# Tensor-engine warm-up matmuls ahead of the first transposes, timed by the embedding gathers and the weight loads

A Trainium2 kernel in raw Bass, reviewed for correctness before it was run.

## The reference

~~~python
import numpy as np
import jax
import jax.numpy as jnp
def _softmax(x, axis=-1):
    return jax.nn.softmax(x, axis=axis)
def _gelu(x):
    return jax.nn.gelu(x, approximate=True)
def _silu(x):
    return jax.nn.silu(x)
def _sigmoid(x):
    return jax.nn.sigmoid(x)
def _layernorm(x, axis=-1, eps=1e-05):
    m = jnp.mean(x, axis=axis, keepdims=True)
    v = jnp.var(x, axis=axis, keepdims=True)
    return (x - m) / jnp.sqrt(v + eps)
def _scatter_add(tgt, idx, src, axis=0):
    return tgt.at[idx].add(src)
def _segment_sum(src, seg, n):
    return jax.ops.segment_sum(src, seg, n)
kernel_name = 'mk_dlrm_tower_d1_rec_r8_8b07ad'
def setup_inputs(seed: int=0):
    np.random.seed(seed)
    _w = jnp.asarray
    def _rec_inputs():
        import jax
        import jax.numpy as jnp
        _tk = jax.random.key(seed)
        dense_ctx = jax.random.normal(jax.random.fold_in(_tk, 190), (2048, 16), jnp.float32)
        ids = jnp.stack([jax.random.randint(jax.random.fold_in(_tk, 200 + f), (2048,), 0, v, jnp.int32) for f, v in enumerate([12500, 1250, 125000, 1000, 125000, 12500, 12500, 1250, 1250, 1000, 1000, 1000, 1000, 1250, 1250, 1000, 125000, 12500, 1250, 1250, 12500, 125000, 125000, 1000, 1250, 1000, 1000, 1000, 1000, 12500, 12500, 1000, 1000, 12500, 125000, 125000, 1250, 1000, 125000])], axis=1)
        tbl_0 = 0.05 * jax.random.normal(jax.random.fold_in(_tk, 500 + 0), (12500, 16), jnp.float32)
        tbl_1 = 0.05 * jax.random.normal(jax.random.fold_in(_tk, 500 + 1), (1250, 16), jnp.float32)
        tbl_2 = 0.05 * jax.random.normal(jax.random.fold_in(_tk, 500 + 2), (125000, 16), jnp.float32)
        tbl_3 = 0.05 * jax.random.normal(jax.random.fold_in(_tk, 500 + 3), (1000, 16), jnp.float32)
        tbl_4 = 0.05 * jax.random.normal(jax.random.fold_in(_tk, 500 + 4), (125000, 16), jnp.float32)
        tbl_5 = 0.05 * jax.random.normal(jax.random.fold_in(_tk, 500 + 5), (12500, 16), jnp.float32)
        tbl_6 = 0.05 * jax.random.normal(jax.random.fold_in(_tk, 500 + 6), (12500, 16), jnp.float32)
        tbl_7 = 0.05 * jax.random.normal(jax.random.fold_in(_tk, 500 + 7), (1250, 16), jnp.float32)
        tbl_8 = 0.05 * jax.random.normal(jax.random.fold_in(_tk, 500 + 8), (1250, 16), jnp.float32)
        tbl_9 = 0.05 * jax.random.normal(jax.random.fold_in(_tk, 500 + 9), (1000, 16), jnp.float32)
        tbl_10 = 0.05 * jax.random.normal(jax.random.fold_in(_tk, 500 + 10), (1000, 16), jnp.float32)
        tbl_11 = 0.05 * jax.random.normal(jax.random.fold_in(_tk, 500 + 11), (1000, 16), jnp.float32)
        tbl_12 = 0.05 * jax.random.normal(jax.random.fold_in(_tk, 500 + 12), (1000, 16), jnp.float32)
        tbl_13 = 0.05 * jax.random.normal(jax.random.fold_in(_tk, 500 + 13), (1250, 16), jnp.float32)
        tbl_14 = 0.05 * jax.random.normal(jax.random.fold_in(_tk, 500 + 14), (1250, 16), jnp.float32)
        tbl_15 = 0.05 * jax.random.normal(jax.random.fold_in(_tk, 500 + 15), (1000, 16), jnp.float32)
        tbl_16 = 0.05 * jax.random.normal(jax.random.fold_in(_tk, 500 + 16), (125000, 16), jnp.float32)
        tbl_17 = 0.05 * jax.random.normal(jax.random.fold_in(_tk, 500 + 17), (12500, 16), jnp.float32)
        tbl_18 = 0.05 * jax.random.normal(jax.random.fold_in(_tk, 500 + 18), (1250, 16), jnp.float32)
        tbl_19 = 0.05 * jax.random.normal(jax.random.fold_in(_tk, 500 + 19), (1250, 16), jnp.float32)
        tbl_20 = 0.05 * jax.random.normal(jax.random.fold_in(_tk, 500 + 20), (12500, 16), jnp.float32)
        tbl_21 = 0.05 * jax.random.normal(jax.random.fold_in(_tk, 500 + 21), (125000, 16), jnp.float32)
        tbl_22 = 0.05 * jax.random.normal(jax.random.fold_in(_tk, 500 + 22), (125000, 16), jnp.float32)
        tbl_23 = 0.05 * jax.random.normal(jax.random.fold_in(_tk, 500 + 23), (1000, 16), jnp.float32)
        tbl_24 = 0.05 * jax.random.normal(jax.random.fold_in(_tk, 500 + 24), (1250, 16), jnp.float32)
        tbl_25 = 0.05 * jax.random.normal(jax.random.fold_in(_tk, 500 + 25), (1000, 16), jnp.float32)
        tbl_26 = 0.05 * jax.random.normal(jax.random.fold_in(_tk, 500 + 26), (1000, 16), jnp.float32)
        tbl_27 = 0.05 * jax.random.normal(jax.random.fold_in(_tk, 500 + 27), (1000, 16), jnp.float32)
        tbl_28 = 0.05 * jax.random.normal(jax.random.fold_in(_tk, 500 + 28), (1000, 16), jnp.float32)
        tbl_29 = 0.05 * jax.random.normal(jax.random.fold_in(_tk, 500 + 29), (12500, 16), jnp.float32)
        tbl_30 = 0.05 * jax.random.normal(jax.random.fold_in(_tk, 500 + 30), (12500, 16), jnp.float32)
        tbl_31 = 0.05 * jax.random.normal(jax.random.fold_in(_tk, 500 + 31), (1000, 16), jnp.float32)
        tbl_32 = 0.05 * jax.random.normal(jax.random.fold_in(_tk, 500 + 32), (1000, 16), jnp.float32)
        tbl_33 = 0.05 * jax.random.normal(jax.random.fold_in(_tk, 500 + 33), (12500, 16), jnp.float32)
        tbl_34 = 0.05 * jax.random.normal(jax.random.fold_in(_tk, 500 + 34), (125000, 16), jnp.float32)
        tbl_35 = 0.05 * jax.random.normal(jax.random.fold_in(_tk, 500 + 35), (125000, 16), jnp.float32)
        tbl_36 = 0.05 * jax.random.normal(jax.random.fold_in(_tk, 500 + 36), (1250, 16), jnp.float32)
        tbl_37 = 0.05 * jax.random.normal(jax.random.fold_in(_tk, 500 + 37), (1000, 16), jnp.float32)
        tbl_38 = 0.05 * jax.random.normal(jax.random.fold_in(_tk, 500 + 38), (125000, 16), jnp.float32)
        _rk = jax.random.fold_in(_tk, 7)
        W_top1 = 0.0606339 * jax.random.normal(jax.random.fold_in(_tk, 801), (272, 512), jnp.float32)
        W_top2 = 0.0441942 * jax.random.normal(jax.random.fold_in(_tk, 802), (512, 256), jnp.float32)
        W_top3 = 0.0625 * jax.random.normal(jax.random.fold_in(_tk, 803), (256, 1), jnp.float32)
        b_top1 = jnp.zeros((512,), jnp.float32)
        b_top2 = jnp.zeros((256,), jnp.float32)
        return (dense_ctx, ids, tbl_0, tbl_1, tbl_2, tbl_3, tbl_4, tbl_5, tbl_6, tbl_7, tbl_8, tbl_9, tbl_10, tbl_11, tbl_12, tbl_13, tbl_14, tbl_15, tbl_16, tbl_17, tbl_18, tbl_19, tbl_20, tbl_21, tbl_22, tbl_23, tbl_24, tbl_25, tbl_26, tbl_27, tbl_28, tbl_29, tbl_30, tbl_31, tbl_32, tbl_33, tbl_34, tbl_35, tbl_36, tbl_37, tbl_38, W_top1, b_top1, W_top2, b_top2, W_top3)
    dense_ctx, ids, tbl_0, tbl_1, tbl_2, tbl_3, tbl_4, tbl_5, tbl_6, tbl_7, tbl_8, tbl_9, tbl_10, tbl_11, tbl_12, tbl_13, tbl_14, tbl_15, tbl_16, tbl_17, tbl_18, tbl_19, tbl_20, tbl_21, tbl_22, tbl_23, tbl_24, tbl_25, tbl_26, tbl_27, tbl_28, tbl_29, tbl_30, tbl_31, tbl_32, tbl_33, tbl_34, tbl_35, tbl_36, tbl_37, tbl_38, W_top1, b_top1, W_top2, b_top2, W_top3 = _rec_inputs()
    def _L0_rec_setup():
        import jax, jax.numpy as jnp
        import numpy as np
        B, F0, D = (256, 39, 16)
        LAYER_SIZES = [128, 128, 128]
        key = jax.random.key(seed)
        ks = jax.random.split(key, 1 + 2 * len(LAYER_SIZES))
        inputs = jax.random.normal(ks[0], (B, F0, D), dtype=jnp.float32)
        out = {'inputs': inputs}
        field_nums = [F0]
        for i, size in enumerate(LAYER_SIZES):
            fk = field_nums[-1]
            fan_in = F0 * fk
            scale = np.sqrt(2.0 / (fan_in + size)).astype(np.float32)
            out[f'w{i}'] = jax.random.normal(ks[1 + 2 * i], (F0, fk, size), dtype=jnp.float32) * scale
            out[f'b{i}'] = jnp.zeros((size,), dtype=jnp.float32)
            field_nums.append(size // 2)
        return out
    _L0_rec_all = _L0_rec_setup()
    _L0_rec_in = {k: v for k, v in _L0_rec_all.items() if k in ('w0', 'w1', 'w2', 'b0', 'b1', 'b2')}
    del _L0_rec_all
    return {'dense_ctx': dense_ctx, 'ids': ids, 'tbl_0': tbl_0, 'tbl_1': tbl_1, 'tbl_2': tbl_2, 'tbl_3': tbl_3, 'tbl_4': tbl_4, 'tbl_5': tbl_5, 'tbl_6': tbl_6, 'tbl_7': tbl_7, 'tbl_8': tbl_8, 'tbl_9': tbl_9, 'tbl_10': tbl_10, 'tbl_11': tbl_11, 'tbl_12': tbl_12, 'tbl_13': tbl_13, 'tbl_14': tbl_14, 'tbl_15': tbl_15, 'tbl_16': tbl_16, 'tbl_17': tbl_17, 'tbl_18': tbl_18, 'tbl_19': tbl_19, 'tbl_20': tbl_20, 'tbl_21': tbl_21, 'tbl_22': tbl_22, 'tbl_23': tbl_23, 'tbl_24': tbl_24, 'tbl_25': tbl_25, 'tbl_26': tbl_26, 'tbl_27': tbl_27, 'tbl_28': tbl_28, 'tbl_29': tbl_29, 'tbl_30': tbl_30, 'tbl_31': tbl_31, 'tbl_32': tbl_32, 'tbl_33': tbl_33, 'tbl_34': tbl_34, 'tbl_35': tbl_35, 'tbl_36': tbl_36, 'tbl_37': tbl_37, 'tbl_38': tbl_38, 'W_top1': W_top1, 'b_top1': b_top1, 'W_top2': W_top2, 'b_top2': b_top2, 'W_top3': W_top3, 'L0_rec_w0': _L0_rec_in['w0'], 'L0_rec_w1': _L0_rec_in['w1'], 'L0_rec_w2': _L0_rec_in['w2'], 'L0_rec_b0': _L0_rec_in['b0'], 'L0_rec_b1': _L0_rec_in['b1'], 'L0_rec_b2': _L0_rec_in['b2']}
def reference(dense_ctx, ids, tbl_0, tbl_1, tbl_2, tbl_3, tbl_4, tbl_5, tbl_6, tbl_7, tbl_8, tbl_9, tbl_10, tbl_11, tbl_12, tbl_13, tbl_14, tbl_15, tbl_16, tbl_17, tbl_18, tbl_19, tbl_20, tbl_21, tbl_22, tbl_23, tbl_24, tbl_25, tbl_26, tbl_27, tbl_28, tbl_29, tbl_30, tbl_31, tbl_32, tbl_33, tbl_34, tbl_35, tbl_36, tbl_37, tbl_38, W_top1, b_top1, W_top2, b_top2, W_top3, L0_rec_w0, L0_rec_w1, L0_rec_w2, L0_rec_b0, L0_rec_b1, L0_rec_b2):
    import jax
    import jax.numpy as jnp
    def _L0_rec_ref(inputs, w0, w1, w2, b0, b1, b2):
        import jax, jax.numpy as jnp
        import numpy as np
        B, F0, D = (256, 39, 16)
        LAYER_SIZES = [128, 128, 128]
        x0 = inputs
        xk = inputs
        params = [(w0, b0), (w1, b1), (w2, b2)]
        n_layers = len(params)
        direct = []
        for idx, (W, b) in enumerate(params):
            z = jnp.einsum('bhd,bkd,hks->bsd', x0, xk, W) + b[None, :, None]
            z = jax.nn.relu(z)
            if idx != n_layers - 1:
                half = z.shape[1] // 2
                xk = z[:, :half, :]
                direct.append(z[:, half:, :])
            else:
                direct.append(z)
        logit = jnp.sum(jnp.concatenate(direct, axis=1), axis=-1)
        return logit
    e = jnp.stack([tbl_0[ids[:, 0]], tbl_1[ids[:, 1]], tbl_2[ids[:, 2]], tbl_3[ids[:, 3]], tbl_4[ids[:, 4]], tbl_5[ids[:, 5]], tbl_6[ids[:, 6]], tbl_7[ids[:, 7]], tbl_8[ids[:, 8]], tbl_9[ids[:, 9]], tbl_10[ids[:, 10]], tbl_11[ids[:, 11]], tbl_12[ids[:, 12]], tbl_13[ids[:, 13]], tbl_14[ids[:, 14]], tbl_15[ids[:, 15]], tbl_16[ids[:, 16]], tbl_17[ids[:, 17]], tbl_18[ids[:, 18]], tbl_19[ids[:, 19]], tbl_20[ids[:, 20]], tbl_21[ids[:, 21]], tbl_22[ids[:, 22]], tbl_23[ids[:, 23]], tbl_24[ids[:, 24]], tbl_25[ids[:, 25]], tbl_26[ids[:, 26]], tbl_27[ids[:, 27]], tbl_28[ids[:, 28]], tbl_29[ids[:, 29]], tbl_30[ids[:, 30]], tbl_31[ids[:, 31]], tbl_32[ids[:, 32]], tbl_33[ids[:, 33]], tbl_34[ids[:, 34]], tbl_35[ids[:, 35]], tbl_36[ids[:, 36]], tbl_37[ids[:, 37]], tbl_38[ids[:, 38]]], axis=1)
    z = _L0_rec_ref(e, L0_rec_w0, L0_rec_w1, L0_rec_w2, L0_rec_b0, L0_rec_b1, L0_rec_b2)
    z = z.reshape(z.shape[0], -1)
    h = jnp.concatenate([z, dense_ctx], axis=1)
    h = jnp.maximum(h @ W_top1 + b_top1, 0.0)
    h = jnp.maximum(h @ W_top2 + b_top2, 0.0)
    y = h @ W_top3
    return y
_drawn_inputs = setup_inputs
def setup_inputs(seed=0):
    import zlib
    import numpy as np
    out = dict(_drawn_inputs(seed))
    spreads = {'b_top1': (0.0, 2.0),
     'b_top2': (0.0, 2.0),
     'L0_rec_b0': (0.0, 0.343),
     'L0_rec_b1': (0.0, 0.524),
     'L0_rec_b2': (0.0, 0.8)}
    factors = {'tbl_0': 8.0,
     'tbl_1': 8.0,
     'tbl_2': 8.0,
     'tbl_3': 8.0,
     'tbl_4': 8.0,
     'tbl_5': 8.0,
     'tbl_6': 8.0,
     'tbl_7': 8.0,
     'tbl_8': 8.0,
     'tbl_9': 8.0,
     'tbl_10': 8.0,
     'tbl_11': 8.0,
     'tbl_12': 8.0,
     'tbl_13': 8.0,
     'tbl_14': 8.0,
     'tbl_15': 8.0,
     'tbl_16': 8.0,
     'tbl_17': 8.0,
     'tbl_18': 8.0,
     'tbl_19': 8.0,
     'tbl_20': 8.0,
     'tbl_21': 8.0,
     'tbl_22': 8.0,
     'tbl_23': 8.0,
     'tbl_24': 8.0,
     'tbl_25': 8.0,
     'tbl_26': 8.0,
     'tbl_27': 8.0,
     'tbl_28': 8.0,
     'tbl_29': 8.0,
     'tbl_30': 8.0,
     'tbl_31': 8.0,
     'tbl_32': 8.0,
     'tbl_33': 8.0,
     'tbl_34': 8.0,
     'tbl_35': 8.0,
     'tbl_36': 8.0,
     'tbl_37': 8.0,
     'tbl_38': 8.0,
     'L0_rec_w0': 8.0,
     'L0_rec_w1': 6.252,
     'L0_rec_w2': 4.773,
     'dense_ctx': 8.0}
    for name, (base, spread) in spreads.items():
        noise = np.random.default_rng([zlib.crc32(name.encode()), seed]).standard_normal(out[name].shape)
        drawn = base * np.exp(spread * noise) if base else spread * noise
        out[name] = jnp.asarray(drawn.astype(out[name].dtype))
    for name, factor in factors.items():
        out[name] = (out[name] * factor).astype(out[name].dtype)
    return out
~~~

## The kernel before

This version passed the check below.

Parts that the change does not touch are left out, as marked.

~~~python
import concourse.bass as bass
from concourse import mybir
from contextlib import ExitStack
F32 = mybir.dt.float32
I32 = mybir.dt.int32
F32R = mybir.dt.float32r
ALU = mybir.AluOpType
ACT = mybir.ActivationFunctionType
AXIS = mybir.AxisListType
B, F, D, P = 2048, 39, 16, 128
S = 128
HALF = S // 2
GROUPS = B // P
CHUNKS = 4
CB = P // CHUNKS
N = CB * D
DIAG = 3
T0 = 7
R0 = DIAG * F
R0_LAST = 2 * F
TX = 20
WRAP = 20
COLS = B * D
QUAD = 4
RING = 4
SL0, SLX = -(-T0 // QUAD), TX // QUAD
SLC = SL0 + 2 * SLX
L0_FIRST = range(0, T0, QUAD)
FIRST_TILE = (0, 4, 16, 8, 12)
V, G = "VectorE", "GpSimd"
SPLITS = {0: [(0, 0, 2, V), (0, 2, 2, V)],
          1: [(0, 0, 2, V), (1, 0, 2, V), (2, 0, 2, G), (2, 3, 1, V), (3, 0, 2, V), (4, 0, 2, V)],
          2: [(0, 0, 2, G), (1, 0, 2, G), (2, 0, 2, G), (2, 3, 1, G), (3, 0, 2, G), (4, 0, 2, G)]}
EARLY = {1: 5, 2: 4}
def splits_in(n, k):
    return [s for s in SPLITS[n] if s[0] == k]
BEHIND = {1: False, 2: True}
assert all(splits_in(n, k) for n in (1, 2) for k in range(5))
SPLITS_C = sum(len(SPLITS[n]) for n in SPLITS)
def lows(n, engine):
    return sum(who == engine for _, _, _, who in SPLITS[n])
LOWS_C = {who: sum(lows(n, who) for n in SPLITS) for who in (V, G)}
COPIES_C = lows(1, V) + lows(2, V)
assert lows(0, G) == 0
GATHERS_AHEAD = 14
GATHERS_FIRST = [range(14, 26), range(26, F), range(0, 10), range(10, 20)]
GATHERS_AT = [range(20, 30), range(30, F), range(0, 10), range(10, 20)]
SPREAD_PAIRS = (16, 17, 18, 19, 12, 13, 14, 15)
COPIED_PAIRS = 12
SPREAD_EARLY = 3
PARTS = 6
PLACES, tile = {}, 0
for n in (1, 0, 2):
    PLACES[n] = []
    for _, _, m, _ in SPLITS[n]:
        PLACES[n].append(tile % PARTS)
        tile += m if m > 1 else 0
assert all(place + m <= PARTS for n in SPLITS for (_, _, m, _), place in zip(SPLITS[n], PLACES[n]))
SPLIT_TILES = {n: [(FIRST_TILE if n else L0_FIRST)[k] + at + i
                   for k, at, m, _ in SPLITS[n] for i in range(m) if m > 1] for n in SPLITS}
PLAIN_TILES = {n: [t for t in range(TX - 1 if n else T0) if t not in SPLIT_TILES[n]] for n in SPLITS}
W_ORDER = (1, 2, 0)
W_SPLITS = {n: len(SPLIT_TILES[n]) + (n > 0) for n in SPLITS}
X0_DIAG_DMAS, X0_PAIRS_DMAS, ST_DMAS = 2 * DIAG, 3, 2
RAW_DMAS, WEIGHT_DMAS, TOP_FIRST_DMAS, TOP_DMAS = 2, 3, 5, 7
H1, H2, DENSE = 512, 256, 16
DENSE_ROWS = 2 * 32 + DENSE
BT2, WT3 = 3 + H1 // P, 3 + (H1 + H2) // P
COLUMNS = WT3 + H2 // P
NB = 512
assert CB < NB < B and all(k == 0 for k, _, _, _ in SPLITS[0])
def top_order():
    steps, last = [], B // NB - 1
    for n in range(B // NB):
        steps += [("h1", n, m) for m in range(H1 // P)]
        if n > 1:
            steps.insert(len(steps) + 1 - H1 // P, ("y", n - 2, 0))
        if n > 0:
            steps += [("h2", n - 1, m) for m in range(H2 // P)]
    steps += [("h2", last, 0), ("y", last - 1, 0), ("h2", last, 1), ("y", last, 0)]
    return steps
TOP_ORDER = top_order()
TOP_STEPS = len(TOP_ORDER)
TOP_PLAIN = 2
TOP_SPLITS = ["w1a", "w1b", (1, 0), (1, 1), "w2"]
TOP_SPLITS_AHEAD = len(TOP_SPLITS)
TOP_SPLITS += [(n, j) for n in range(2, B // NB) for j in range(2)]
def step_of(kind, n, m):
    return TOP_ORDER.index((kind, n, m)) + 1
def build(nc, tables, ids, dense_t, w0f, w0s, w1, w2, small, wt1, wt1c, wt2, out):
    xt = nc.dram_tensor("x0_transposed", [F + WRAP, COLS], F32, kind="Internal").ap()
    sums = nc.dram_tensor("sums", [2, P, B], F32, kind="Internal").ap()
    ctx = ExitStack()
    with ctx:
        def sb(name, shape, dt=F32):
            return ctx.enter_context(nc.sbuf_tensor(name, shape, dt))
        def ps(name):
            return ctx.enter_context(nc.psum_tensor(name, [P, N], F32))
        def sem(name):
            return ctx.enter_context(nc.semaphore(name))
        x0_diag = sb("x0_diag", [P, T0 + 1, N])
        hi_parts = sb("hi_parts", [P, PARTS, N], F32R)
        lo_parts = sb("lo_parts", [P, PARTS, N], F32R)
        half_parts = sb("half_parts", [P, N], F32R)
        logit01 = sb("logit01", [P, NB])
        logit2 = sb("logit2", [P, NB])
        idx = sb("idx", [P, F], I32)
        emb = sb("emb", [P, F * D])
        ident = sb("ident", [F, F + WRAP])
        rows0 = sb("rows0", [F, N])
        by_diag = sb("by_diag", [F, T0 + 1, R0])
        by_pair = sb("by_pair", [F, F + 1 - 2 * COPIED_PAIRS, HALF])
        w_plain = [sb(f"w{n}_plain", [P, len(PLAIN_TILES[n]), S]) for n in SPLITS]
        w_hi = [sb(f"w{n}_hi", [P, W_SPLITS[n], S], F32R) for n in SPLITS]
        w_lo = [sb(f"w{n}_lo", [P, W_SPLITS[n], S], F32R) for n in SPLITS]
        columns = sb("columns", [P, COLUMNS])
        with ExitStack() as chunks_only:
            x0_pairs = [chunks_only.enter_context(nc.sbuf_tensor(f"x0_pairs{i}", [P, TX, N], F32))
                        for i in (1, 0)][::-1]
            prod = chunks_only.enter_context(nc.sbuf_tensor("prod", [P, RING, QUAD, N], F32))
        top_parts = sb("top_parts", [P, TX, N], F32R)
        sb("x0_pairs0_held", [P, TX, N])
        h1_split = sb("h1_split", [P, RING, QUAD, N], F32R)
        b0_sb, b1_sb, b2_sb = (columns[:, i:i + 1] for i in range(3))
        bt1_sb, bt2_sb, wt3_sb = (columns[:, i:j] for i, j in ((3, BT2), (BT2, WT3), (WT3, COLUMNS)))
        def early_part(first, tiles):
            return x0_pairs[1][:, first:first + 4, :].rearrange("p a n -> p (a n)")[:, 0:tiles * S]
        w0_raw, w0_swapped = early_part(0, T0)[0:R0], early_part(4, T0)[0:R0]
        w_raw = [w0_raw[:, 0:W_SPLITS[0] * S], early_part(8, W_SPLITS[1]), early_part(12, W_SPLITS[2])]
        def top_part(first, n):
            return x0_pairs[0][:, first:first + n, :].rearrange("p a n -> p (a n)")
        wt1a_sb, wt1b_sb, wt1c_sb = top_part(0, 1), top_part(1, 1), top_part(2, 1)[0:DENSE_ROWS]
        wt2_sb = top_part(3, 2).rearrange("p (t n) -> p t n", n=H2)
        dense_sb = top_part(5, 4)[0:DENSE_ROWS]
        h2_sb = top_part(9, 4).rearrange("p (i m n) -> p i m n", i=2, n=NB)
        y_sb = top_part(5, 4)[96:97]
        early01, early2 = top_part(17, 3), top_part(13, 3)
        window01, window2 = logit01[:, NB - P:], logit2[:, NB - P:]
        h1_sb = x0_diag[:].rearrange("p (i m) n -> p i m n", i=2)
        def split_tiles(first, n):
            return top_parts[:, first:first + n, :].rearrange("p a n -> p (a n)")
        w1_parts = [(split_tiles(j, 1), split_tiles(2 + j, 1)) for j in range(2)]
        w2_parts = (split_tiles(4, 2), split_tiles(6, 2))
        def logit_parts(n, j):
            return split_tiles(8 + 2 * (n % 2) + j, 1), split_tiles(12 + 2 * (n % 2) + j, 1)
        def h1_parts(n, m):
            return h1_split[:, n % 2, m, :], h1_split[:, 2 + n % 2, m, :]
        dense_parts = hi_parts[0:DENSE_ROWS, 0:B // N].rearrange("p t n -> p (t n)")
        wt1c_parts = half_parts[0:DENSE_ROWS]
        z = [ps("z0"), ps("z1"), ps("z2")]
        hi_copy = ctx.enter_context(nc.psum_tensor("hi_copy", [P, 2, N], F32))
        direct01 = ps("direct01")
        xk1, xk2 = ps("xk1"), ps("xk2")
        xk0 = xk2
        top = [z[0], xk1, z[1], direct01, xk2, z[2]]
        ident_zero = sem("ident_zero")
        ident_ready = sem("ident_ready")
        first_stored = sem("first_stored")
        first_pairs_in = sem("first_pairs_in")
        rows0_turned = sem("rows0_turned")
        rows0_ready = sem("rows0_ready")
        chosen_ready = sem("chosen_ready")
        spread = sem("spread")
        spread_ready = sem("spread_ready")
        swapped_in = sem("swapped_in")
        raw_in = sem("raw_in")
        w0_summed = sem("w0_summed")
        w_hi_ready = sem("w_hi_ready")
        w_split = sem("w_split")
        weights_in = sem("weights_in")
        top_first_in = sem("top_first_in")
        top_weights_in = sem("top_weights_in")
        first_idx_in = sem("first_idx_in")
        idx_in = sem("idx_in")
        waits_held = sem("waits_held")
        gathered = sem("gathered")
        xt_stored = sem("xt_stored")
        x0_diag_in = sem("x0_diag_in")
        x0_pairs_in = [sem(f"x0_pairs_in{i}") for i in range(2)]
        prod_ready = sem("prod_ready")
        hi_ready = sem("hi_ready")
        hi_copied = sem("hi_copied")
        xk0_ready = sem("xk0_ready")
        lo_ready = {V: sem("lo_vector_ready"), G: sem("lo_gpsimd_ready")}
        slot_free = sem("slot_free")
        xk_ready = [sem("xk1_ready"), sem("xk2_ready")]
        direct01_ready = sem("direct01_ready")
        direct2_ready = sem("direct2_ready")
        summed01 = sem("summed01")
        summed2 = sem("summed2")
        windows_zero = sem("windows_zero")
        window01_stored = sem("window01_stored")
        window2_stored = sem("window2_stored")
        h_ready = sem("h_ready")
        h_relu = sem("h_relu")
        top_hi_ready = sem("top_hi_ready")
        top_lo_ready = sem("top_lo_ready")
        split_hi_ready = sem("split_hi_ready")
        split_lo_ready = sem("split_lo_ready")
        h1_lo_ready = sem("h1_lo_ready")
        y_stored = sem("y_stored")
        def low_part(engine, layer, pos, at, m, place, copy, done):
            held, rows = prod[:, pos % RING], P if layer else R0
            if m == 1:
                hi = direct01[0:HALF] if copy else half_parts[0:HALF].bitcast(F32)
                engine.tensor_tensor(half_parts[0:HALF], held[0:HALF, at, :], hi,
                                     ALU.subtract).then_inc(done, 1)
            else:
                hi = (hi_copy[0:rows, 0:m, :] if copy else
                      hi_parts[0:rows, place:place + m, :].bitcast(F32))
                engine.tensor_tensor(lo_parts[0:rows, place:place + m, :], held[0:rows, at:at + m, :],
                                     hi, ALU.subtract).then_inc(done, 1)
        spread_banks = [z[1], hi_copy[:, 0, :], hi_copy[:, 1, :]]
        spread_to = ([x0_diag[0:R0, t, :] for t in range(T0)]
                     + [x0_pairs[0][:, t, :] for t in SPREAD_PAIRS])
        def chosen(first, *dims):
            rows = ident[0:F, first:]
            return bass.AP(tensor=rows.tensor, offset=rows.offset, ap=[rows.ap[0], *dims])
        pair_columns = by_pair[:].rearrange("f g h -> f (g h)")
        spread_by = ([by_diag[:, t, :] for t in range(T0)]
                     + [pair_columns[:, (t - COPIED_PAIRS) * P:(t + 1 - COPIED_PAIRS) * P]
# ... lines 222 to 227 left out
        def diag_band(engine, chunk, i):
            rows = slice(i * F, (i + 1) * F)
            shifted = bass.AP(tensor=chunk.tensor, offset=chunk[i:i + F].offset,
                              ap=[[COLS, F], [DIAG * COLS, T0], [1, N]])
            engine.dma_start(x0_diag[rows, 0:T0, :], shifted).then_inc(x0_diag_in, 16)
# ... lines 233 to 251 left out
        def _(sp):
# ... lines 253 to 256 left out
            for raw, w, first in zip(w_raw[1:], (w1, w2), plain):
                sp.dma_start(raw.rearrange("p (t s) -> p t s", s=S), w[:, first:]).then_inc(raw_in, 16)
            loads = [(w_plain[1][:], w1[:, 0:plain[0]]), (w_plain[2][:], w2[:, 0:plain[1]]),
                     (columns[:], small)]
            assert len(loads) == WEIGHT_DMAS
            for dst, src in loads:
                sp.dma_start(dst, src).then_inc(weights_in, 16)
            sums_done = sp.alloc_register("sums_done")
            slots_done = sp.alloc_register("slots_done")
            def ahead(value):
                return value if isinstance(value, int) else sp.snap(value)
            def store_group(bt):
                first = ahead(bt * (P * D))
                sp.wait_ge(gathered, 16 * F * (bt + 1))
                store_rows(sp, bt, first, slice(0, P), xt_stored)
            def first_chunk():
                sp.wait_ge(gathered, 16 * F)
                store_rows(sp, 0, 0, slice(0, CB), first_stored)
                store_rows(sp, 0, 0, slice(CB, P), xt_stored)
# ... lines 276 to 340 left out
            with sp.Fori(0, GROUPS - 1) as bt:
                group(bt, False)
            group(GROUPS - 1, True)
            sp.wait_ge(h_relu, TOP_STEPS)
            sp.dma_start(out, y_sb).then_inc(y_stored, 16)
            sp.wait_ge(y_stored, 16)
        @block.gpsimd
        def _(pool):
# ... lines 349 to 364 left out
            def gather(fields):
                for f in fields:
                    nc.gpsimd.indirect_dma_start(
                        out=emb[:, f * D:(f + 1) * D], out_offset=None, in_=tables[f],
                        in_offset=bass.IndirectOffsetOnAxis(ap=idx[:, f:f + 1], axis=0),
                    ).then_inc(gathered, 16)
            def lows_of(n, chunk, done, split, pos):
                for i, (k, at, m, who) in enumerate(SPLITS[n]):
# ... lines 373 to 379 left out
            def group(bt, fields_at):
                for c in range(CHUNKS):
# ... lines 382 to 391 left out
                    if c == 1 and len(fields_at[2]):
                        pool.wait_ge(gathered, 16 * (bt + 2) * F)
                        pool.sem_inc(waits_held, 1)
                        load_indices(bt + 2)
            start_group(0, True)
            gather(range(F))
            pool.wait_ge(gathered, 16 * F)
            load_indices(1)
            pool.wait_ge(first_stored, 16 * ST_DMAS)
# ... lines 401 to 409 left out
        def _(dve):
# ... lines 411 to 415 left out
            nc.vector.tensor_tensor(w_raw[0], w_raw[0], w0_swapped[:, 0:split], ALU.add
                                    ).then_inc(w0_summed, 1)
            nc.vector.tensor_tensor(w_plain[0][0:R0].rearrange("p t s -> p (t s)"), w0_raw[:, split:],
                                    w0_swapped[:, split:], ALU.add).then_inc(w0_summed, 1)
            for i, n in enumerate(W_ORDER):
# ... lines 421 to 525 left out
            with dve.Fori(1, GROUPS - 1) as bt:
                group(bt, False)
            group(GROUPS - 1, True)
            def low_of_split(i):
                full, hi, lo = top_split(TOP_SPLITS[i])
# ... lines 531 to 557 left out
        def _(act):
# ... lines 559 to 616 left out
                               ).then_inc(w_hi_ready, 1)
            def take_spread(items):
                for i in items:
                    rows = spread_to[i].shape[0]
                    act.wait_ge(spread, i + 1)
                    nc.scalar.copy(spread_to[i], spread_banks[i % len(spread_banks)][0:rows]
                                   ).then_inc(spread_ready, 1)
            act.wait_ge(weights_in, 16 * WEIGHT_DMAS)
            act.wait_ge(gathered, 16 * F)
            take_spread(range(0, 1))
            act.wait_ge(first_stored, 16 * ST_DMAS)
            for half in range(2):
                src = xt[half:half + 2 * COPIED_PAIRS, 0:N].rearrange(
                    "(t two) n -> t two n", two=2)[:, 0, :]
                nc.scalar.dma_start(x0_pairs[0][half * HALF:(half + 1) * HALF, 0:COPIED_PAIRS, :],
                                    src.partition_broadcast(HALF)).then_inc(first_pairs_in, 16)
            take_spread(range(1, T0))
            for (k, at, m, _), place in zip(SPLITS[0], PLACES[0]):
                act.wait_ge(prod_ready, k + 1)
                nc.scalar.copy(hi_parts[0:R0, place:place + m, :], prod[0:R0, k, at:at + m, :]
                               ).then_inc(hi_ready, 1)
            take_spread(range(T0, T0 + SPREAD_EARLY))
            hand_on(0, xk1, b0_sb, SL0)
            direct_0()
            take_spread(range(T0 + SPREAD_EARLY, len(spread_to)))
            act.wait_ge(spread_ready, len(spread_to))
            act.wait_ge(xt_stored, 16 * ST_DMAS)
            load_last_band(0, 1)
            def group(bt, last):
                before = SL0 + bt * CHUNKS * SLC
                used_by = {place + i: before - SLX + k for (k, _, m, _), place
                           in zip(SPLITS[2], PLACES[2]) if m > 1 for i in range(m)}
                for c in range(CHUNKS):
                    chunk = bt * CHUNKS + c
                    slot, pos = SL0 + chunk * SLC, SL0 + c * SLC
                    act.wait_ge(prod_ready, slot + 1)
                    if c < CHUNKS - 1:
                        load_second_half(bt, c + 1)
                    elif not last:
                        load_second_half(bt + 1, 0)
                    round_splits(1, slice(0, EARLY[1]), slot, pos, used_by, chunk)
                    direct_2(chunk, slot)
                    if not (last and c == CHUNKS - 1):
                        copy_xk0(chunk + 1)
                    round_splits(1, slice(EARLY[1], None), slot, pos, used_by, chunk)
                    slot, pos = slot + SLX, pos + SLX
                    if not (last and c == CHUNKS - 1):
                        round_splits(0, slice(0, None), slot, pos, used_by, chunk)
                        act.wait_ge(prod_ready, slot + SL0)
                    hand_on(1, xk2, b1_sb, slot)
                    nc.scalar.activation(direct01[0:HALF], z[1][HALF:P], ACT.Relu, bias=b1_sb[HALF:P]
                                         ).then_inc(direct01_ready, 1)
                    if c + 2 < CHUNKS:
                        load_last_band(bt, c + 2)
                    elif not last:
                        load_last_band(bt + 1, c + 2 - CHUNKS)
                    if last and c == CHUNKS - 1:
                        round_splits(2, slice(0, None), slot, pos, used_by, chunk)
                    else:
                        slot, pos = slot + SL0, pos + SL0
                        round_splits(2, slice(0, EARLY[2]), slot, pos, used_by, chunk)
                        hand_on(0, xk1, b0_sb, slot)
                        act.wait_ge(summed01, chunk + 2)
                        direct_0()
                        round_splits(2, slice(EARLY[2], None), slot, pos, used_by, chunk)
            with act.Fori(0, GROUPS - 1) as bt:
                group(bt, False)
            group(GROUPS - 1, True)
            act.wait_ge(top_first_in, 16 * TOP_FIRST_DMAS)
            act.wait_ge(top_weights_in, 16 * TOP_DMAS)
            act.wait_ge(prod_ready, SLC * CHUNKS * GROUPS)
            def high_of_split(i):
                full, hi, _ = top_split(TOP_SPLITS[i])
                nc.scalar.copy(hi, full).then_inc(split_hi_ready, 1)
            for i in range(TOP_SPLITS_AHEAD):
                high_of_split(i)
            act.wait_ge(slot_free, RING + SLC * CHUNKS * GROUPS)
            nc.scalar.copy(wt1c_parts, wt1c_sb).then_inc(top_hi_ready, 1)
            for n in range(B // NB):
                cols = slice(n * NB, (n + 1) * NB)
                nc.scalar.copy(dense_parts[:, cols], dense_sb[:, cols]).then_inc(top_hi_ready, 1)
                if n == 0:
                    direct_2(GROUPS * CHUNKS, SLC * CHUNKS * GROUPS)
            for step, (kind, n, m) in enumerate(TOP_ORDER):
                act.wait_ge(h_ready, step + 1)
                acc = top[step % len(top)]
                if kind == "h1":
                    nc.scalar.activation(h1_sb[:, n % 2, m, :], acc[:], ACT.Relu,
                                         bias=bt1_sb[:, m:m + 1])
                    nc.scalar.activation(h1_parts(n, m)[0], acc[:], ACT.Relu,
                                         bias=bt1_sb[:, m:m + 1]).then_inc(h_relu, 1)
                    if m == H1 // P - 1 and n + 2 < B // NB:
                        if n + 2 == B // NB - 1:
                            act.wait_ge(summed01, GROUPS * CHUNKS + 1)
                            act.wait_ge(summed2, GROUPS * CHUNKS + 2)
                        for j in range(2):
                            high_of_split(TOP_SPLITS.index((n + 2, j)))
                elif kind == "h2":
                    nc.scalar.activation(h2_sb[:, n % 2, m, :], acc[:], ACT.Relu,
                                         bias=bt2_sb[:, m:m + 1]).then_inc(h_relu, 1)
                else:
                    nc.scalar.copy(y_sb[:, n * NB:(n + 1) * NB], acc[0:1, :]).then_inc(h_relu, 1)
        @block.tensor
        def _(pe):
            def plain_part(n, t, i, held, first, last):
                rows = P if n else R0_LAST if t + i == T0 - 1 else R0
                w = w_plain[n][0:rows, PLAIN_TILES[n].index(t + i), :]
                return nc.tensor.matmul(z[n][:], w, held[0:rows, i, :], start=first, stop=last)
            def split_part(n, t, s, place, lows, first, last):
                _, at, m, who = s
                hi, lo = w_hi[n], w_lo[n]
                pe.wait_ge(lo_ready[who], lows[who] + 1)
                if m == 1:
                    terms = [(lo[:, W_SPLITS[n] - 1, :], half_parts[:]),
                             (hi[:, W_SPLITS[n] - 1, :], half_parts[:])]
                else:
                    terms = []
                    for i in range(m):
                        j = SPLIT_TILES[n].index(t + at + i)
                        rows = P if n else R0
                        p_hi, p_lo = hi_parts[0:rows, place + i, :], lo_parts[0:rows, place + i, :]
                        w_h, w_l = hi[0:rows, j, :], lo[0:rows, j, :]
                        terms += [(w_l, p_hi), (w_h, p_lo), (w_h, p_hi)]
                for i, (w, x) in enumerate(terms):
                    ins = nc.tensor.matmul(z[n][:], w, x, start=(first and i == 0),
                                           stop=(last and i == len(terms) - 1))
                return ins
            def split_parts(n, k, lows):
                for s, place in zip(SPLITS[n], PLACES[n]):
                    if s[0] == k:
                        ins = split_part(n, FIRST_TILE[k], s, place, lows, False,
                                         s is SPLITS[n][-1])
                        lows[s[3]] = lows[s[3]] + 1
                ins.then_inc(slot_free, 1)
            def layer(n, slot, pos, lows):
                last_slot = len(FIRST_TILE) - 1
                for k, t in enumerate(FIRST_TILE):
                    held = prod[:, (pos + k) % RING]
                    plain = [i for i in range(QUAD)
                             if not any(at <= i < at + m for _, at, m, _ in splits_in(n, k))]
                    pe.wait_ge(prod_ready, slot + k + 1)
                    for i in plain:
                        plain_part(n, t, i, held, k == 0 and i == plain[0], False)
                    if not BEHIND[n]:
                        split_parts(n, k, lows)
                    elif k > 0:
                        split_parts(n, k - 1, lows)
                if BEHIND[n]:
                    split_parts(n, last_slot, lows)
            def layer0(slot, pos, lows):
                pe.wait_ge(prod_ready, slot + SL0)
                held = prod[:, (pos + SL0 - 1) % RING]
                t = L0_FIRST[SL0 - 1]
                for i in range(T0 - t):
                    plain_part(0, t, i, held, i == 0, False)
                for i in range(QUAD):
                    if L0_FIRST[0] + i not in SPLIT_TILES[0]:
                        plain_part(0, L0_FIRST[0], i, prod[:, pos % RING], False, False)
                for i, (s, place) in enumerate(zip(SPLITS[0], PLACES[0])):
                    ins = split_part(0, 0, s, place, lows, False, i == len(SPLITS[0]) - 1)
                    lows[s[3]] = lows[s[3]] + 1
                ins.then_inc(slot_free, SL0)
            def spread_rows(items):
                for i in items:
                    if i >= len(spread_banks):
                        pe.wait_ge(spread_ready, i + 1 - len(spread_banks))
                    rows = spread_to[i].shape[0]
                    nc.tensor.matmul(spread_banks[i % len(spread_banks)][0:rows], spread_by[i],
                                     rows0[:], start=True, stop=True).then_inc(spread, 1)
            pe.wait_ge(ident_ready, 1)
            pe.wait_ge(gathered, 16 * F)
            for d in range(D):
                ins = nc.tensor.transpose(z[1][0:F, d:N:D], emb[0:CB, d:F * D:D], ident[0:CB, 0:CB])
            ins.then_inc(rows0_turned, 1)
            pe.wait_ge(chosen_ready, T0 + 3)
            pe.wait_ge(rows0_ready, 1)
            spread_rows(range(QUAD))
            nc.tensor.matmul(xk0[0:R0], by_diag[:, T0, :], rows0[:], start=True, stop=True
                             ).then_inc(xk0_ready, 1)
            spread_rows(range(QUAD, T0 + SPREAD_EARLY))
            pe.wait_ge(w0_summed, 2)
            pe.wait_ge(w_split, 3)
            pe.wait_ge(weights_in, 16 * WEIGHT_DMAS)
            layer0(0, 0, {V: 0, G: 0})
            spread_rows(range(T0 + SPREAD_EARLY, len(spread_to)))
            pe.wait_ge(spread_ready, len(spread_to))
            def top_plain(tiles):
                pe.wait_ge(top_first_in, 16 * TOP_FIRST_DMAS)
                for m in tiles:
                    rows = slice(m * P, (m + 1) * P)
                    for j, w in enumerate((wt1a_sb, wt1b_sb)):
                        nc.tensor.matmul(top[m][:], w[:, rows], top_logits(0)[j], start=(j == 0),
                                         stop=False)
            def three(w_parts, x_parts, rows):
                (w_hi, w_lo), (x_hi, x_lo) = w_parts, x_parts
                return [(w_lo[:, rows], x_hi), (w_hi[:, rows], x_lo), (w_hi[:, rows], x_hi)]
            def group(bt, last):
                for c in range(CHUNKS):
                    chunk = bt * CHUNKS + c
                    slot, pos = SL0 + chunk * SLC, SL0 + c * SLC
                    lows = {V: len(SPLITS[0]) + chunk * LOWS_C[V], G: chunk * LOWS_C[G]}
                    pe.wait_ge(direct01_ready, 2 * chunk + 1)
                    layer(1, slot, pos, lows)
                    slot, pos = slot + SLX, pos + SLX
                    if not (last and c == CHUNKS - 1):
                        layer0(slot, pos, lows)
                        slot, pos = slot + SL0, pos + SL0
                    else:
                        top_plain(range(TOP_PLAIN))
                    pe.wait_ge(summed2, chunk + 2)
                    layer(2, slot, pos, lows)
            with pe.Fori(0, GROUPS - 1) as bt:
                group(bt, False)
            group(GROUPS - 1, True)
            pe.wait_ge(summed01, GROUPS * CHUNKS + 1)
            pe.wait_ge(summed2, GROUPS * CHUNKS + 1)
            pe.wait_ge(direct01_ready, 2 * GROUPS * CHUNKS)
            top_plain(range(TOP_PLAIN, H1 // P))
            for step, (kind, n, m) in enumerate(TOP_ORDER):
                acc = top[step % len(top)]
                if step == len(top) - 1:
                    pe.wait_ge(summed2, GROUPS * CHUNKS + 2)
                if step >= len(top):
                    pe.wait_ge(h_relu, step - len(top) + 1)
                cols, rows = slice(n * NB, (n + 1) * NB), slice(m * P, (m + 1) * P)
                begun = kind == "h1" and n == 0
                terms = []
                if kind == "h1":
                    if not begun:
                        pe.wait_ge(split_lo_ready, TOP_SPLITS.index((n, 1)) + 1)
                        for j in range(2):
                            terms += three(w1_parts[j], logit_parts(n, j), rows)
                    terms.append((wt1c_parts[:, rows], dense_parts[:, cols]))
                elif kind == "h2":
                    pe.wait_ge(split_lo_ready, TOP_SPLITS.index("w2") + 1)
                    pe.wait_ge(h1_lo_ready, (n + 1) * (H1 // P))
                    for k in range(H1 // P):
                        at = slice(k * H2 + m * P, k * H2 + (m + 1) * P)
                        terms += three(w2_parts, h1_parts(n, k), at)
                else:
                    terms = [(wt3_sb[:, k:k + 1], h2_sb[:, n % 2, k, :]) for k in range(H2 // P)]
                for k, (w, x) in enumerate(terms):
                    if kind == "h1" and k == len(terms) - 1:
                        pe.wait_ge(top_lo_ready, n + 2)
                    if kind == "y":
                        pe.wait_ge(h_relu, step_of("h2", n, k))
                    ins = nc.tensor.matmul(acc[0:w.shape[1]], w, x, start=(k == 0 and not begun),
                                           stop=(k == len(terms) - 1))
                ins.then_inc(h_ready, 1)
def kernel(**inputs):
    import numpy as np
    import concourse.bacc as bacc
    from concourse.bass_utils import run_bass_kernel_spmd
    raw = {k: np.asarray(v) for k, v in inputs.items()}
    h = np.arange(F)
    w0 = raw["L0_rec_w0"]
    w0f = np.zeros((R0, T0, S), w0.dtype)
    w0s = np.zeros((R0, T0, S), w0.dtype)
    for j in range(F // 2 + 1):
        t, rows = j // DIAG, slice(j % DIAG * F, (j % DIAG + 1) * F)
        w0f[rows, t] = w0[h, (h + j) % F]
        if j > 0:
            w0s[rows, t] = w0[(h + j) % F, h]
    def by_tile(w, n):
        rows = w.reshape(F * HALF, S)
        tiles = [rows[t * P:(t + 1) * P] for t in PLAIN_TILES[n] + SPLIT_TILES[n]]
        tiles.append(np.concatenate([rows[(TX - 1) * P:]] * 2))
        return np.ascontiguousarray(np.stack(tiles, axis=1))
    def thrice(rows):
        out = np.zeros((DENSE_ROWS, rows.shape[1]), rows.dtype)
        for first in (0, 32, 64):
            out[first:first + DENSE] = rows
        return out
    arrays = {f"in_tbl_{f}": raw[f"tbl_{f}"] for f in range(F)}
    arrays.update(
        in_ids=raw["ids"],
        in_dense_t=thrice(raw["dense_ctx"].T),
        in_wt1c=thrice(raw["W_top1"][2 * P:]),
        in_w0f=w0f.reshape(R0, T0 * S),
        in_w0s=w0s.reshape(R0, T0 * S),
        in_w1=by_tile(raw["L0_rec_w1"], 1),
        in_w2=by_tile(raw["L0_rec_w2"], 2),
        in_small=np.concatenate([raw[k].reshape(-1, P) for k in (
            "L0_rec_b0", "L0_rec_b1", "L0_rec_b2", "b_top1", "b_top2", "W_top3")]).T.copy(),
        in_wt1=raw["W_top1"],
        in_wt2=raw["W_top2"],
    )
    nc = bacc.Bacc("TRN2", target_bir_lowering=False, num_devices=1)
    aps = {k: nc.dram_tensor(k, a.shape, mybir.dt.from_np(a.dtype), kind="ExternalInput").ap()
           for k, a in arrays.items()}
    out = nc.dram_tensor("out_y", (1, B), F32, kind="ExternalOutput").ap()
    names = ["ids", "dense_t", "w0f", "w0s", "w1", "w2", "small", "wt1", "wt1c", "wt2"]
    build(nc, [aps[f"in_tbl_{f}"] for f in range(F)], *(aps["in_" + k] for k in names), out)
    r = run_bass_kernel_spmd(nc, [arrays], core_ids=[0])
    return r.results[0]["out_y"].reshape(B, 1)
~~~

## The change

The tensor engine idles while the first 39 embedding gathers land, so its clock is still gated down when the transposes and the first layers begin. The change issues 14 full-width matmuls on weights that are already loaded, into the bank `z[2]`, which the tensor engine does not otherwise use until layer 2. They start once all but the last `WARM_GATHERS` gathers have been counted, so that they end near the arrival of the last rows. Their results are never meant to be used.

~~~diff
--- before.py
+++ after.py
@@ -47,8 +47,9 @@
 GATHERS_AT = [range(20, 30), range(30, F), range(0, 10), range(10, 20)]
 SPREAD_PAIRS = (16, 17, 18, 19, 12, 13, 14, 15)
 COPIED_PAIRS = 12
 SPREAD_EARLY = 3
+WARM_GATHERS, WARM_MATMULS = 8, 14
 PARTS = 6
 PLACES, tile = {}, 0
 for n in (1, 0, 2):
     PLACES[n] = []
@@ -783,8 +784,14 @@
                     rows = spread_to[i].shape[0]
                     nc.tensor.matmul(spread_banks[i % len(spread_banks)][0:rows], spread_by[i],
                                      rows0[:], start=True, stop=True).then_inc(spread, 1)
             pe.wait_ge(ident_ready, 1)
+            pe.wait_ge(weights_in, 16 * WEIGHT_DMAS)
+            pe.wait_ge(gathered, 16 * (F - WARM_GATHERS))
+            for i in range(WARM_MATMULS):
+                nc.tensor.matmul(z[2][:], w_plain[1][:, 0, :],
+                                 w_plain[1][:, 0:N // S, :].rearrange("p t s -> p (t s)"),
+                                 start=True, stop=True)
             pe.wait_ge(gathered, 16 * F)
             for d in range(D):
                 ins = nc.tensor.transpose(z[1][0:F, d:N:D], emb[0:CB, d:F * D:D], ident[0:CB, 0:CB])
             ins.then_inc(rows0_turned, 1)
~~~

## The check

The check is the build for the chip, then a run in the instruction-level simulator with its race detector on. The run must end, and the outputs must be finite and agree with the reference within bounds. The ways it can end:

A. it passes
B. a data race: two accesses to the same memory (SBUF, PSUM or DRAM) that nothing orders, a PSUM bank conflict among them
C. a semaphore race: a wait that different increments can meet, or an increment or clear that is not ordered with a wait and can change what the wait sees
D. deadlock or hang: instructions wait on each other for ever, whether the build finds the cycle, the simulator stops, or the run times out
E. NaN or inf turns up in an output or on the way
F. wrong values: finite, but they differ from the reference by more than the check allows
G. a read of memory that was never written or still holds another tile's data, or an access out of bounds
H. the build refuses the kernel: no space, an operand or instruction that the hardware rules do not allow, or a check of the builder such as low-precision accumulation
I. the chip stops the program with an error

## The review, before the run

**The partial wait on `gathered` (least trusted).** At the start Pool runs `gather(range(F))`. This puts 39 indirect DMAs in flight, each with `.then_inc(gathered, 16)`, and no wait stands between them. The final count is 16 * 39 = 624. The new line `pe.wait_ge(gathered, 16 * (F - WARM_GATHERS))` waits for 496 while up to 39 increments are outstanding.

The Trainium skill's DMA page says that DMAs are not ordered with each other, even on one queue. It also says that when DMAs in flight share a semaphore, an intermediate count does not tell which ones have landed. So any 31 of the 39 gathers, or a mix of partial completions, can meet 496, and the other eight gathers' increments are unordered with the wait.

No data hangs on this wait. The warm-up reads only `w_plain[1]`, and the transposes still sit behind `pe.wait_ge(gathered, 16 * F)`. A detector that judges the semaphore itself will still object.

The shown waits on `gathered` elsewhere use full multiples of 16 * F: `16 * F`, `16 * F * (bt + 1)` and `16 * (bt + 2) * F`. At those counts every gather issued so far has landed. Where part of a batch is needed early, the kernel uses a separate semaphore, such as `first_stored` beside `xt_stored` or `top_first_in` beside `top_weights_in`. The passing version therefore shows no precedent for a wait at a partial DMA count.

**`z[2]`, second doubt.** In the earlier version the tensor engine first writes `z[2]` in layer 2 of chunk 0, after `pe.wait_ge(summed2, chunk + 2)`. ScalarE's loop starts at bt = 0 and calls `direct_2(chunk, slot)` before that layer. This call presumably consumes `z[2]` for a chunk that does not exist, so a left-out line probably initialises the bank from VectorE or ScalarE. The warm-up is ordered only after `ident_ready`, `weights_in` and part of `gathered`. If the initial write is neither upstream of those waits nor ordered after the warm-up, the two writes race. The shown lines cannot close this.

ScalarE's later read should be ordered. The warm-up precedes `layer0` in tensor program order, and `layer0` ends in `ins.then_inc(slot_free, SL0)`, on which `hand_on` presumably waits.

**`w_plain[1]`.** It is written by one of the three loads that increment `weights_in`. The wait `16 * WEIGHT_DMAS` = 48 is the full count, so the read is safe. The second wait for 48 further down passes at once.

**Shapes.** N = 32 * 16 = 512, so N // S = 4. `SPLIT_TILES[1]` is {0, 1, 4, 5, 16, 17, 8, 9, 12, 13}, which leaves 9 plain tiles out of 19. The slice `0:4` fits, and `p t s -> p (t s)` is contiguous. The stationary operand is [128, 128], the moving operand [128, 512], and the output is one 2 KiB bank. All operands are fp32.

**Accumulation bits.** Each warm-up matmul has `start=True, stop=True` and no open group shares the bank. Layer 2 begins with its own start flag, so stale bits do no harm.

**Hang.** The shown SP lines issue the weight loads before the first-chunk store. ScalarE already waits for `weights_in` and then for all gathers. No shown line makes either wait depend on the tensor engine, so no cycle appears.

**Numerics.** The products of weights are finite. Layer 2 of chunk 0 overwrites `z[2]`, and the value seen by the first `direct_2` belongs to no batch row. `spread_banks` uses `z[1]` and `hi_copy`, and the transposes use `z[1]`, so neither touches `z[2]`.

**Later increments.** The full wait for 624 still precedes the reads of `emb`, as before.

Chances: A 0.27, B 0.17, C 0.50, D 0.02, E 0.01, F 0.01, G 0.01, H 0.01, I 0.00.

Forecast: C.

## The result

The version failed with a semaphore race.

~~~text
SemaphoreRace: PE (I-3039) waits for semaphore $120 gathered >= 496, which can be met by Pool (I-278) (incremented it to 16), Pool (I-281) (incremented it to 32), Pool (I-284) (incremented it to 48), Pool (I-287) (incremented it to 64), Pool (I-290) (incremented it to 80), Pool (I-293) (incremented it to 96), Pool (I-296) (incremented it to 112), Pool (I-299) (incremented it to 128), Pool (I-302) (incremented it to 144), Pool (I-305) (incremented it to 160), Pool (I-308) (incremented it to 176), Pool (I-311) (incremented it to 192), Pool (I-314) (incremented it to 208), Pool (I-317) (incremented it to 224), Pool (I-320) (incremented it to 240), Pool (I-323) (incremented it to 256), Pool (I-326) (incremented it to 272), Pool (I-329) (incremented it to 288), Pool (I-332) (incremented it to 304), Pool (I-335) (incremented it to 320), Pool (I-338) (incremented it to 336), Pool (I-341) (incremented it to 352), Pool (I-344) (incremented it to 368), Pool (I-347) (incremented it to 384), Pool (I-350) (incremented it to 400), Pool (I-353) (incremented it to 416), Pool (I-356) (incremented it to 432), Pool (I-359) (incremented it to 448), Pool (I-362) (incremented it to 464), Pool (I-365) (incremented it to 480), Pool (I-368) (incremented it to 496) and also by Pool (I-302) (incremented it [cut]
~~~

## The repair

A later version passed the same check. Against the failing version:

~~~diff
--- before.py
+++ after.py
@@ -152,18 +152,19 @@
         hi_copy = ctx.enter_context(nc.psum_tensor("hi_copy", [P, 2, N], F32))
         direct01 = ps("direct01")
         xk1, xk2 = ps("xk1"), ps("xk2")
         xk0 = xk2
         top = [z[0], xk1, z[1], direct01, xk2, z[2]]
         ident_zero = sem("ident_zero")
         ident_ready = sem("ident_ready")
         first_stored = sem("first_stored")
         first_pairs_in = sem("first_pairs_in")
+        gathers_begun = sem("gathers_begun")
         rows0_turned = sem("rows0_turned")
         rows0_ready = sem("rows0_ready")
         chosen_ready = sem("chosen_ready")
         spread = sem("spread")
         spread_ready = sem("spread_ready")
         swapped_in = sem("swapped_in")
         raw_in = sem("raw_in")
         w0_summed = sem("w0_summed")
         w_hi_ready = sem("w_hi_ready")
@@ -389,19 +390,21 @@
                     split, pos = split + len(SPLITS[1]), pos + SLX
                     if not (isinstance(bt, int) and bt == GROUPS - 1 and c == CHUNKS - 1):
                         split, pos = split + len(SPLITS[0]), pos + SL0
                     lows_of(2, chunk, done, split, pos)
                     if c == 1 and len(fields_at[2]):
                         pool.wait_ge(gathered, 16 * (bt + 2) * F)
                         pool.sem_inc(waits_held, 1)
                         load_indices(bt + 2)
             start_group(0, True)
-            gather(range(F))
+            gather(range(0, F - WARM_GATHERS))
+            pool.sem_inc(gathers_begun, 1)
+            gather(range(F - WARM_GATHERS, F))
             pool.wait_ge(gathered, 16 * F)
             load_indices(1)
             pool.wait_ge(first_stored, 16 * ST_DMAS)
             pool.wait_ge(rows0_turned, 1)
             start_group(1, False)
             gather(range(0, GATHERS_AHEAD))
             group(0, GATHERS_FIRST)
             with pool.Fori(1, GROUPS - 2) as bt:
                 group(bt, GATHERS_AT)
@@ -780,19 +783,19 @@
             def spread_rows(items):
                 for i in items:
                     if i >= len(spread_banks):
                         pe.wait_ge(spread_ready, i + 1 - len(spread_banks))
                     rows = spread_to[i].shape[0]
                     nc.tensor.matmul(spread_banks[i % len(spread_banks)][0:rows], spread_by[i],
                                      rows0[:], start=True, stop=True).then_inc(spread, 1)
             pe.wait_ge(ident_ready, 1)
             pe.wait_ge(weights_in, 16 * WEIGHT_DMAS)
-            pe.wait_ge(gathered, 16 * (F - WARM_GATHERS))
+            pe.wait_ge(gathers_begun, 1)
             for i in range(WARM_MATMULS):
                 nc.tensor.matmul(z[2][:], w_plain[1][:, 0, :],
                                  w_plain[1][:, 0:N // S, :].rearrange("p t s -> p (t s)"),
                                  start=True, stop=True)
             pe.wait_ge(gathered, 16 * F)
             for d in range(D):
                 ins = nc.tensor.transpose(z[1][0:F, d:N:D], emb[0:CB, d:F * D:D], ident[0:CB, 0:CB])
             ins.then_inc(rows0_turned, 1)
             pe.wait_ge(chosen_ready, T0 + 3)
~~~

## Which parts matter

Each of these was run through the same check:

- only the part of the repair at lines 161 to 161 (from `rows0_turned = sem("rows0_turned")`) of the failing version: failed with a semaphore race, as before
- the repair without its part at lines 398 to 398 (from `gather(range(F))`) of the failing version: deadlocked ("DeadlockException: Deadlock detected! / simulate(): machine quiescent with 42 timeline(s) still parked — deadlock: /   core 0 I-1258: parked on SemWait { wait: SyncWait { sync_type: semaphore, id: 105, ant_name: Some("rows0_turned"), wait_mode: sem_ge_imm, wait_value: Some(1), wait_reg: None }, receive_overhead_ns: 7 }")
- the repair without its part at lines 789 to 789 (from `pe.wait_ge(gathered, 16 * (F - WARM_GATHERS))`) of the failing version: failed with a semaphore race, as before

## Why

**The lines at fault.** Pool runs `gather(range(F))`. This issues F = 39 indirect DMAs back to back, each with `.then_inc(gathered, 16)`, and nothing waits between them. The change adds a wait on the tensor engine at `pe.wait_ge(gathered, 16 * (F - WARM_GATHERS))`, which is 16 * 31 = 496, while the whole batch raises the semaphore to 624.

**The arithmetic of the message.** No wait separates the 39 increments, so the order in which they land is open. Any 31 of the 39 bring the count to 496.

The tool prints one such set in full. It runs from `Pool (I-278) (incremented it to 16)` to `Pool (I-368) (incremented it to 496)` in steps of three instruction numbers. That makes (368 - 278) / 3 + 1 = 31 increments, the first 31 gathers in program order.

It then says `and also by Pool (I-302)` and is cut. I-302 is (302 - 278) / 3 = 8 places after the first, so the second set starts at the ninth gather. That fits the last 31 gathers, with the first eight missing, but the cut text does not show where the set ends. Two different sets of increments can satisfy one wait, and that is the race reported.

The older line `pe.wait_ge(gathered, 16 * F)`, a few lines below, does not have this fault. It needs all 39 increments, so their order is irrelevant.

**What the repair does.** It declares a separate semaphore `gathers_begun`. It splits the gathers into `gather(range(0, F - WARM_GATHERS))` and `gather(range(F - WARM_GATHERS, F))`, with `pool.sem_inc(gathers_begun, 1)` between them. The tensor engine now waits on `pe.wait_ge(gathers_begun, 1)`. In the lines shown, one increment raises this semaphore and one value is waited for, so only one event can meet the wait.

**What the partial runs decide.**
- The declaration alone leaves the race. It is only the name that the other two parts use.
- Without the change to the wait, the race stays. Replacing that line is what removes it.
- Without the Pool part, the kernel deadlocks. In the tensor engine's code, the wait on `gathers_begun` comes before the transposes that end in `ins.then_inc(rows0_turned, 1)`. With no increment, the tensor engine stops at that wait and never raises `rows0_turned`. The message shows an instruction parked on `rows0_turned`. Pool has such a wait after its gathers, but the message does not name the engine.

The split of the gathers therefore supplies the signal, and the new wait cures the ambiguity.

**Cure or silence.** It is a real cure of the semaphore fault, but the condition is a different one. The old line asked that 31 gathers' worth of increments had arrived. The new one asks that Pool has passed the point after issuing 31 gathers, since `pool.sem_inc` does not wait on `gathered`. It makes no claim about data that has landed. That is enough here, because the warm-up matmuls read only `w_plain[1]`, guarded by the full count `16 * WEIGHT_DMAS`, and the transposes of `emb` still wait for 16 * F.

**What is not settled.** The repaired version keeps the matmuls into `z[2]` and passes, so the check found no race on them there. Which line orders them against an earlier write of `z[2]`, if there is one, is not shown. Whether the new point in time still warms the clock as well as intended is not shown either. Putting the last eight gathers' increments on a semaphore of their own, with every later wait that counts them on `gathered` changed to match, would be another possible repair (not run).

## On a chip

By the lines shown, this wait would do no harm to the results on a chip: if it is met by another set of gathers, only the start of the warm-up matmuls moves, since they read no gathered data and the full wait still guards `emb`. The ambiguity itself is real, because the Trainium skill's page on DMA says that an intermediate count of a semaphore shared by DMAs in flight does not tell which data has landed. No run on a chip is shown.

## The review in hindsight

The review named the cause and the letter. The deciding step was "So any 31 of the 39 gathers, or a mix of partial completions, can meet 496". It followed from counting 39 unseparated increments in `gather(range(F))` against a wait for 31 of them. It also kept apart the harmless data question ("No data hangs on this wait") and the semaphore question, and did not let the first excuse the second.

One support was stated more firmly than the shown lines allow: "At those counts every gather issued so far has landed". For SP's wait on `16 * F * (bt + 1)`, that also needs Pool to hold back the next group's gathers, and the lines that issue those gathers inside Pool's `group` are left out. The forecast did not depend on it.

The second doubt, `z[2]` at 0.17, was fairly marked as something the shown lines could not close. The repaired version keeps those matmuls and passes.

## What to carry to other kernels

When a wait is added on a semaphore that several DMAs in flight share, count the increments outstanding at that point: a threshold below their total can be met by different subsets, and here the race detector refused it although no data depended on the wait. Wait for the full count, and check that no later DMA can raise the semaphore before the earlier ones have landed. If only a point in another engine's progress is wanted, use a separate semaphore with a single increment there, and remember that a `sem_inc` right after issuing DMAs, with no wait for them in between, says nothing about their having landed. Add the increment and the wait together, since a wait whose increment is missing deadlocks.
